# A change to a kernel

A Trainium2 kernel in Tile for eight cores. Each change is traced through the code before it is run; then its result is given, and at the end why.

## The inputs

From the reference program:

~~~python
kernel_name = 'mk_macaron_d1_jaxref_r8_440fea'
~~~

The reference program's inputs, by name, type and shape, before any split over the cores:

~~~text
L0_attn_x: bfloat16 [8, 256, 256]
L0_attn_Wq: bfloat16 [256, 256]
L0_attn_bq: bfloat16 [256]
L0_attn_Wk: bfloat16 [64, 256]
L0_attn_bk: bfloat16 [64]
L0_attn_Wv: bfloat16 [64, 256]
L0_attn_bv: bfloat16 [64]
L0_attn_Wo: bfloat16 [256, 256]
L0_attn_bo: bfloat16 [256]
L0_attn_q_gain: bfloat16 [16]
L0_ffn_router_w: bfloat16 [8, 256]
L0_ffn_gate_w: bfloat16 [8, 512, 256]
L0_ffn_up_w: bfloat16 [8, 512, 256]
L0_ffn_down_w: bfloat16 [8, 256, 512]
~~~

## The kernel

This version passes the check below. Parts that the changes do not touch are left out, as marked.

~~~python
import numpy as np
import concourse.bass as bass
import concourse.tile as tile
from concourse import mybir
from concourse.masks import make_identity
BF = mybir.dt.bfloat16
F32 = mybir.dt.float32
I32 = mybir.dt.int32
ALU = mybir.AluOpType
ACT = mybir.ActivationFunctionType
AX = mybir.AxisListType
NE, I, H, S = 8, 512, 256, 256
NH, NKV, HD = 16, 4, 16
NC = 4
LN_EPS = 1e-5
RMS_EPS = 1.1920929e-07
TOP_P = 0.9
# ... lines 18 to 36 left out
class Buf:
    def __init__(self, plan, make, tag=None):
        self.plan, self.make, self.tag = plan, make, tag
        self._t = None
        self.writers, self.readers, self.users = [], [], 0
        self.held = False
# ... lines 43 to 52 left out
ORDER = ("DMA", "SEND", "PE", "DVE", "ACT", "POOL")
HOLD = 0.6
SLACK = 0.25
class Plan:
    def __init__(self, slots):
        self.ops, self.slots, self.prio = [], slots, 0
    def buf(self, make, tag=None):
        return Buf(self, make, tag)
    def op(self, eng, dur, fn, r=(), w=(), after=(), name=""):
# ... lines 62 to 64 left out
        o.fn, o.prio, o.seq, o.name = fn, self.prio, len(self.ops), name
        deps = {id(a): a for a in after}
# ... lines 67 to 72 left out
        o.deps = list(deps.values())
        o.bufs = list({id(b): b for b in (*r, *w)}.values())
        for b in o.bufs:
            b.users += 1
        for b in r:
            b.readers.append(o)
        for b in w:
            if b.readers:
                b.readers, b.writers = [], []
            b.writers.append(o)
        o.end = None
        self.ops.append(o)
# ... lines 85 to 90 stand in the diff
                d.kids.append(o)
        avail = {e: 0.0 for e in ORDER}
        pool = {e: [] for e in ORDER}
        slots = dict(self.slots)
        returns = []
        def enter(o):
            for e in o.alts or (o.eng,):
                pool[e].append(o)
        for o in self.ops:
            if o.ndep == 0:
                enter(o)
        t, done, order = 0.0, 0, []
        while done < len(self.ops):
# ... lines 104 to 107 left out
            for e in ORDER:
# ... lines 109 to 137 left out
                for b in o.bufs:
# ... lines 139 to 142 left out
                    if b.tag and b.users == 0:
                        returns.append((o.end + LAT[e], b.tag))
                for k in o.kids:
                    lat = 0.0 if (k.eng == e == "PE") else 0.12 if k.eng == e else LAT[e]
                    k.ready = max(k.ready, o.end + lat)
                    k.ndep -= 1
                    if k.ndep == 0:
                        enter(k)
            if not progress:
# ... lines 152 to 160 stand in the diff
    return sum(max(c, 8) * 0.000513 + 0.0015 for c in cols)
def dve(n, rate=1.0):
    return 0.063 + n / 960.0 / rate
def act(n):
    return 0.055 + n / 1200.0
def pl(n):
    return 0.1 + n * 0.0022
def kernel(tc, ins, outs):
    nc = tc.nc
    x_d = ins["L0_attn_x"]
    gw, uw, dw = ins["L0_ffn_gate_w"], ins["L0_ffn_up_w"], ins["L0_ffn_down_w"]
    rw = ins["L0_ffn_router_w"]
    out = outs[0]
# ... lines 174 to 185 stand in the diff
        def sb(name, shape, dt=F32):
            cnt[0] += 1
            n = f"{name}_{cnt[0]}"
            return P.buf(lambda: cp.tile(shape, dt, name=n))
        def at(name, shape, dt=F32):
            return P.buf(lambda: pa.tile(shape, dt, name=name, tag="at"), "at")
        def gu(name, shape, dt=F32):
            return P.buf(lambda: pg.tile(shape, dt, name=name, tag="gu"), "gu")
        def ff(name):
            return P.buf(lambda: fp.tile([128, 4, 128], BF, name=name, tag=name), name)
        op = P.op
        def copy(n, dst, src, r, w, name="", first="DVE", rate=2):
            eng = ("DVE", "ACT") if first == "DVE" else ("ACT", "DVE")
            cost = {"DVE": dve(n, rate), "ACT": act(n)}
            op(eng, [cost[e] for e in eng],
               lambda e: V.tensor_copy(out=dst(), in_=src()) if e == "DVE" else A.copy(out=dst(), in_=src()), r=r, w=w, name=name)
        wg_n, wu_n = [sb("wg_n", [128, 1, H], BF), sb("wg_r", [128, 3, H], BF)], [sb("wu_n", [128, 1, H], BF), sb("wu_r", [128, 3, H], BF)]
        wd_n = sb("wd_n", [128, 2, I], BF)
        xin = sb("xin", [128, 2, H], BF)
# ... lines 205 to 237 left out
        for us, buf in arrive:
            op("DMA", us - last_at, lambda: None, w=[buf])
            last_at = us
        tie = lambda: tab[:, 0:64].rearrange("p (a b) -> p a b", a=NE)
        rope = lambda: tab[:, 64:128].rearrange("p (t c) -> p t c", t=2)
        A.preload_act_table_set("exp_and_others")
# ... lines 244 to 249 stand in the diff
        op("DVE", 0.06, lambda: V.memset(mhalf[:], -0.5), w=[mhalf])
        mw = [sb(f"mw{c}", [128, 768], BF) for c in range(NC)]
        W = [cp.tile([128, NE, 768], BF, name=f"W{c}") for c in range(NC)]
        Wgu = [P.buf(None) for _ in range(NC)]
        Wd = [P.buf(None) for _ in range(NC)]
# ... lines 255 to 261 stand in the diff
            inc = cc.remote_dma_broadcast_einops(dst, src, remote_sem=sem, repeat="R p f -> S p R f")
            waits.append((sem, inc, dst))
        def flush():
            for sem, inc, dst in waits:
                cc.wait_inc(sem, inc, acquire=[dst])
            waits.clear()
        sends = []
        def prep(c, lo, hi, sem, wbufs, us):
            tp = gu("tpw", [128, 6, 128], BF)
            for k in range(lo // 256, hi // 256):
                for hc in range(2):
                    if k < 2:
                        b = (wg_n, wu_n)[k][min(c, 1)]
                        src = lambda b=b, hc=hc: b[:, max(c - 1, 0), hc * 128:(hc + 1) * 128]
                    else:
                        b = wd_n
                        src = lambda hc=hc: wd_n[:, hc, c * 128:(c + 1) * 128]
                    op("PE", 0.107, lambda k=k, hc=hc, src=src: T.transpose(tp[:, 2 * k + hc, :], src(), ident[:]),
                       r=[b, ident], w=[tp], name="tpw")
            n = hi - lo
            mwb = P.buf(None)
            copy(n, lambda: mw[c][:, lo:hi], lambda: tp[:, lo // 128:hi // 128, :].rearrange("p a b -> p (a b)"), [tp], [mwb], "mw",
                 "DVE" if c == 0 else "ACT")
            sends.append(op("POOL", 0.05, lambda: send(W[c][:, :, lo:hi], mw[c][:, lo:hi], sem), r=[mwb], after=sends[-1:], name="send"))
            o = op("SEND", us, lambda: None, after=sends[-1:], w=wbufs, name="arrive")
            return o
        op("SEND", 0.5, lambda: None)
        prep(0, 0, 512, cc.sems[NC + 2], [Wgu[0]], 3.5)
# ... lines 290 to 296 stand in the diff
        cmask = sb("cmask", [128, 4, 128], BF)
        cmaskT = sb("cmaskT", [128, 4, 128], BF)
        qpad = [sb(f"qpad{t}", [128, 4, 4, 32], BF) for t in range(2)]
        kpad = [sb(f"kpad{t}", [128, 4, 32], BF) for t in range(2)]
        vaug = [sb(f"vaug{t}", [128, 4, 17], BF) for t in range(2)]
        sqb = [sb(f"sqb{t}", [128, 20, 17]) for t in range(2)]
        def memsets():
            G.memset(cmask[:], 0.0)
            G.affine_select(out=cmask[:], in_=cmask[:], pattern=[[0, 4], [-1, 128]],
                            compare_op=ALU.is_ge, fill=-30000.0, base=0, channel_multiplier=1)
            G.memset(cmaskT[:], 0.0)
            G.affine_select(out=cmaskT[:], in_=cmaskT[:], pattern=[[0, 4], [1, 128]],
                            compare_op=ALU.is_ge, fill=-30000.0, base=0, channel_multiplier=-1)
# ... lines 310 to 316 left out
        P.prio = 0
        rwT = sb("rwT", [128, 2, 8], BF)
        tpr = at("tpr", [128, 2, 8], BF)
        def f():
            for hc in range(2):
                T.transpose(tpr[:, hc, :], rwn[:, hc * 128:(hc + 1) * 128], ident[0:8, 0:8])
        op("PE", 0.13, f, r=[rwn, ident], w=[tpr])
        op("DVE", dve(16), lambda: V.tensor_copy(out=rwT[:], in_=tpr[:]), r=[tpr], w=[rwT])
        srw = sb("srw", [128, 8])
        srp = at("srp", [128, 8])
        def f():
            for hc in range(2):
                T.matmul(srp[:], lhsT=ones[:], rhs=rwT[:, hc, :], start=(hc == 0), stop=(hc == 1))
        op("PE", 0.06, f, r=[ones, rwT], w=[srp])
        op("DVE", dve(8), lambda: V.tensor_copy(out=srw[:], in_=srp[:]), r=[srp], w=[srw])
        def newton(n, rr, r2, v, rrv, r2v, vv, gain=None):
            d = dve(n)
            op("DVE", d, lambda: V.tensor_scalar(out=rrv().bitcast(I32), in0=vv().bitcast(I32), scalar1=-0.5,
                                                 scalar2=MAGIC, op0=ALU.mult, op1=ALU.add), r=[v], w=[rr], name="nw")
            for it in range(2):
                op("DVE", d, lambda: V.tensor_tensor(out=r2v(), in0=rrv(), in1=rrv(), op=ALU.mult), r=[rr], w=[r2], name="nw")
                op("DVE", d, lambda: V.scalar_tensor_tensor(out=r2v(), in0=r2v(), scalar=-0.5, in1=vv(), op0=ALU.mult, op1=ALU.mult),
                   r=[r2, v], w=[r2], name="nw")
                if it == 1 and gain:
                    op(("POOL", "DVE"), (pl(n), d), lambda e: (G if e == "POOL" else V).tensor_tensor(out=rrv(), in0=rrv(), in1=gain[:], op=ALU.mult),
# ... lines 342 to 351 stand in the diff
                    T.transpose(tp[:, hc, :], xn[:, hc * 128:(hc + 1) * 128], ident[:])
            op("PE", pe(128, 128), f, r=[xn, ident], w=[tp], name="tpx")
            xT = sb(f"xT{tag}{t}", [128, 2, 128], BF)
            copy(256, lambda: xT[:], lambda: tp[:], [tp], [xT], "xT")
            return xT
        def ln_transposed(src, tag, t):
            st, mv, rs = sb("lnst", [128, 6]), sb("lnmv", [128, 2]), sb("lnrs", [128, 1])
            op("DVE", dve(256), lambda: V.bn_stats(out=st[:], in_=src[:]), r=[src], w=[st], name="bn")
            op("DVE", 0.08, lambda: V.bn_aggr(out=mv[:], in_=st[:]), r=[st], w=[mv])
            op("DVE", 0.065, lambda: V.tensor_scalar(out=rs[:], in0=mv[:, 1:2], scalar1=LN_EPS, scalar2=None, op0=ALU.add),
# ... lines 362 to 368 stand in the diff
            for t in range(n):
                op("ACT", 0.25, lambda t=t: A.activation(out=pr[:, t], in_=lgv()[:, t], func=ACT.Exp, bias=mx[:, t:t + 1],
                                                        scale=1.0, accum_out=sm[:, t:t + 1]), r=[lg, mx], w=[pr, sm])
            pj = lambda: pr[:].unsqueeze(2).to_broadcast([128, n, NE, NE])
# ... lines 373 to 410 stand in the diff
                for t in range(2):
                    for hc in range(2):
                        T.transpose(tp[:, t, hc, :], xin[:, t, hc * 128:(hc + 1) * 128], ident[:])
            op("PE", 0.43, f, r=[xin, ident], w=[tp], name="tpraw")
            xr = sb("xr", [128, 2, 2, 128], BF)
            copy(512, lambda: xr[:], lambda: tp[:], [tp], [xr], "xr", "ACT")
            st, mv, rs = sb("lnst1", [128, 2, 6]), sb("lnmv1", [128, 2, 2]), sb("lnrs1", [128, 2])
            r2, ve = sb("lnr2", [128, 2]), sb("lnve", [128, 2])
            for t in range(2):
                op("DVE", dve(256), lambda t=t: V.bn_stats(out=st[:, t], in_=xin[:, t, :]), r=[xin], w=[st])
            for t in range(2):
                op("DVE", 0.08, lambda t=t: V.bn_aggr(out=mv[:, t], in_=st[:, t]), r=[st], w=[mv])
            op("DVE", dve(2), lambda: V.tensor_scalar(out=ve[:], in0=mv[:, :, 1], scalar1=LN_EPS, scalar2=None, op0=ALU.add), r=[mv], w=[ve])
            newton(2, rs, r2, ve, lambda: rs[:], lambda: r2[:], lambda: ve[:])
            lg = at("lg", [128, 2, 8])
            def f():
                for t in range(2):
                    for hc in range(2):
# ... lines 429 to 442 stand in the diff
            xb = sb("xb", [128, H], BF)
            op("ACT", act(300), lambda: A.copy(out=xb[:], in_=src[:]), r=[src], w=[xb], name="xb")
            op("DVE", 0.08, lambda: V.bn_aggr(out=mv[:], in_=st[:]), r=[st], w=[mv])
            op("DVE", 0.065, lambda: V.tensor_scalar(out=rs[:], in0=mv[:, 1:2], scalar1=LN_EPS, scalar2=None, op0=ALU.add),
               r=[mv], w=[rs])
            op("POOL", 0.5, lambda: G.tensor_tensor(out=rs[:], in0=rs[:], in1=mhalf[:], op=ALU.pow), r=[rs, mhalf], w=[rs])
            tp = at("tpraw", [128, 2, 128], BF)
            def f():
                for hc in range(2):
                    T.transpose(tp[:, hc, :], xb[:, hc * 128:(hc + 1) * 128], ident[:])
            op("PE", pe(128, 128), f, r=[xb, ident], w=[tp], name="tpraw")
            xr = sb("xr", [128, 2, 128], BF)
            copy(256, lambda: xr[:], lambda: tp[:], [tp], [xr], "xr", "ACT")
            lg = at("lg", [128, 1, 8])
            def f():
                for hc in range(2):
                    T.matmul(lg[:, 0], lhsT=xr[:, hc, :], rhs=rwT[:, hc, :], start=(hc == 0), stop=(hc == 1))
            op("PE", 0.06, f, r=[xr, rwT], w=[lg], name="lg")
            ms, lt = sb("ms", [128, 1, 8]), sb("lt", [128, 1, 8])
            op("DVE", dve(8), lambda: V.tensor_scalar(out=ms[:, 0], in0=srw[:], scalar1=mv[:, 0:1], scalar2=None, op0=ALU.mult),
               r=[srw, mv], w=[ms])
# ... lines 464 to 520 stand in the diff
                        T.transpose(tp[:, hc, r, :], wq_n[:, r, hc * 128:(hc + 1) * 128], ident[:])
# ... lines 522 to 528 stand in the diff
                        T.transpose(tp2[:, hc, r, :], wo_n[:, r, hc * 128:(hc + 1) * 128], ident[:])
            op("PE", 0.27, f, r=[wo_n, ident], w=[tp2])
            op("ACT", act(512), lambda: A.copy(out=woT[:], in_=tp2[:].rearrange("p a b c -> p a (b c)")), r=[tp2], w=[woT])
            op("DVE", 0.07, lambda: V.memset(gaink[:], 4.0), w=[gaink])
            op("DVE", 0.08, lambda: V.tensor_copy(out=gaink[:, 0:16], in_=gain_bf[:]), r=[gain_bf, gaink], w=[gaink])
        def attention(src, dst, t):
            nk = t + 1
            hT = ln_transposed(src, "a", t)
            qT, qT2 = sb("qT", [128, 4, 128], BF), sb("qTm", [128, 4, 128], BF)
            qkv = at("qkv", [128, 384])
            def f():
                for hc in range(2):
                    T.matmul(qkv[:], lhsT=hT[:, hc, :], rhs=wqkvT[:, hc, :], start=(hc == 0), stop=False)
                T.matmul(qkv[:], lhsT=ones[0:1, :], rhs=bqkv[:], start=False, stop=True)
# ... lines 543 to 550 left out
            op("DVE", dve(320), lambda: V.tensor_tensor(out=ta[:], in0=qk(), in1=rp(0, 16), op=ALU.mult), r=[qkv, tab], w=[ta], name="ta")
            op("DVE", dve(340), lambda: V.tensor_reduce(out=ss[:], in_=sq[:], axis=AX.X, op=ALU.add), r=[sq], w=[ss], name="ss")
            newton(20, rr, r2, ss, lambda: rr[:], lambda: r2[:], lambda: ss[:], gaink)
            op("DVE", dve(160), lambda: V.tensor_tensor(out=tb[:, :, 0:8], in0=qk()[:, :, 8:16], in1=rp(16, 24), op=ALU.mult),
               r=[qkv, tab], w=[tb], name="tb")
            op("DVE", dve(160), lambda: V.tensor_tensor(out=tb[:, :, 8:16], in0=qk()[:, :, 0:8], in1=rp(24, 32), op=ALU.mult),
               r=[qkv, tab], w=[tb], name="tb")
            op("DVE", dve(320), lambda: V.tensor_tensor(out=ta[:], in0=ta[:], in1=tb[:], op=ALU.add), r=[ta, tb], w=[ta], name="rope")
            op("ACT", act(64), lambda: A.copy(out=vaug[t][:, :, 0:16], in_=qkv[:, 320:384].rearrange("p (a b) -> p a b", a=4)),
               r=[qkv], w=[vaug[t]], name="v")
            op("DVE", dve(64), lambda: V.tensor_tensor(out=kpad[t][:, :, 0:16], in0=ta[:, 16:20, :],
                                                      in1=rr[:, 16:20].unsqueeze(2).to_broadcast([128, 4, 16]), op=ALU.mult),
               r=[ta, rr], w=[kpad[t]], name="kpad")
            for r in range(4):
                op("DVE", dve(64), lambda r=r: V.tensor_tensor(
                    out=qpad[t][:, r, :, 0:16],
                    in0=ta[:, 0:16, :].rearrange("p (g r) d -> p r g d", g=4)[:, r],
                    in1=rr[:, 0:16].rearrange("p (g r) -> p r g", g=4)[:, r].unsqueeze(2).to_broadcast([128, 4, 16]), op=ALU.mult),
                   r=[ta, rr], w=[qpad[t]], name="qpad")
            tp = at("tpq", [128, 5, 128], BF)
            def f():
                T.transpose(tp[:, 4, :], kpad[t][:].rearrange("p a b -> p (a b)"), ident[:])
                for r in range(4):
                    T.transpose(tp[:, r, :], qpad[t][:, r].rearrange("p a b -> p (a b)"), ident[:])
            op("PE", pe(*[128] * 5), f, r=[qpad[t], kpad[t], ident], w=[tp], name="tpq")
            copy(128, lambda: kT[0][:, t * 128:(t + 1) * 128], lambda: tp[:, 4, :], [tp], [kTh[t]], "kT")
            copy(512, lambda: qT[:], lambda: tp[:, 0:4, :], [tp], [qT], "qT", "ACT")
            mx = sb("amx", [128, 4, 4])
# ... lines 579 to 585 stand in the diff
                        for j in range(nr):
                            T.matmul(sps[:, j, :], lhsT=qT[32 * g:32 * g + 32, rp_ + j, :],
                                     rhs=kT[0][32 * g:32 * g + 32, 0:nk * 128],
                                     start=False, stop=(j == nr - 1), skip_group_check=True)
                    op("PE", pe(nr * 128, 512), f, r=[qT, *kTh[:nk], cmask, ident], w=[sps], name="sps")
                    op("DVE", dve(512), lambda g=g, rp_=rp_, sps=sps: V.tensor_reduce(out=mx[:, g, rp_:rp_ + nr], in_=sps[:], axis=AX.X, op=ALU.max),
                       r=[sps], w=[mx], name="max")
            op("DVE", dve(16), lambda: V.tensor_scalar(out=qpad[t][:, :, :, 16].rearrange("p r g -> p g r"), in0=mx[:], scalar1=-1.0,
                                                      scalar2=None, op0=ALU.mult), r=[mx, qpad[t]], w=[qpad[t]], name="negmax")
            tp2 = at("tpq2", [128, 4, 128], BF)
            def f():
                for r in range(4):
                    T.transpose(tp2[:, r, :], qpad[t][:, r].rearrange("p a b -> p (a b)"), ident[:])
# ... lines 599 to 601 left out
            for g in range(4):
                for kt in reversed(range(nk)):
                    sps = at("spt", [128, 4, 128])
                    by_pe = kt == t and g >= 2
                    def f(g=g, kt=kt, sps=sps, by_pe=by_pe):
                        if by_pe:
                            T.matmul(sps[:], lhsT=ident[:], rhs=cmaskT[:], start=True, stop=False)
                        T.matmul(sps[:], lhsT=kT[0][32 * g:32 * g + 32, kt * 128:(kt + 1) * 128], rhs=qT2[32 * g:32 * g + 32],
                                 start=not by_pe, stop=True)
# ... lines 611 to 613 left out
                    if kt == t and not by_pe:
                        op("POOL", 0.58, lambda pt=pt: G.affine_select(out=pt[:], in_=pt[:], pattern=[[0, 4], [1, 128]],
                                                                      compare_op=ALU.is_ge, fill=0.0, base=0, channel_multiplier=-1),
                           r=[pt], w=[pt], name="aff")
                    pts[g, kt] = pt
            ops = at("ops", [128, 16, 17])
            for g in range(4):
                def f(g=g):
                    for r in range(4):
                        for kt in range(nk):
                            T.matmul(ops[:, 4 * g + r, :], lhsT=pts[g, kt][:, r, :], rhs=vaug[kt][:, g, :],
                                     start=(kt == 0), stop=(kt == nk - 1))
# ... lines 626 to 628 left out
            op("DVE", dve(256), lambda: V.tensor_tensor(out=on[:], in0=ops[:, :, 0:16], in1=rec[:].unsqueeze(2).to_broadcast([128, 16, 16]),
                                                       op=ALU.mult), r=[ops, rec], w=[on], name="on")
            tp3 = at("tpo", [128, 2, 128], BF)
            def f():
                for ec in range(2):
                    T.transpose(tp3[:, ec, :], on[:, ec * 8:(ec + 1) * 8, :].rearrange("p a b -> p (a b)"), ident[:])
            op("PE", pe(128, 128), f, r=[on, ident], w=[tp3], name="tpo")
            oT = sb("oT", [128, 2, 128], BF)
            copy(256, lambda: oT[:], lambda: tp3[:], [tp3], [oT], "oT")
            yps = at("yps", [128, 256])
            def f():
                T.matmul(yps[:], lhsT=ones[0:1, :], rhs=bo[:], start=True, stop=False)
                for ec in range(2):
                    T.matmul(yps[:], lhsT=oT[:, ec, :], rhs=woT[:, ec, :], start=False, stop=(ec == 1))
            op("PE", pe(256, 256, 256), f, r=[oT, woT, ones, bo], w=[yps], name="yps")
            op("DVE", dve(256), lambda: V.tensor_tensor(out=dst[:], in0=yps[:], in1=src[:], op=ALU.add), r=[yps, src], w=[dst], name="x2")
# ... lines 645 to 677 stand in the diff
        col.__exit__(None, None, None)
~~~

## The check

Each version is built for the chip and then run in the instruction-level simulator with its race detector on. The run must end, and the outputs must be finite and agree with the reference within bounds. A version can fail by a data race, a semaphore race, a deadlock, NaN or inf, wrong values, a read of memory that it has not written, or a refusal by the build. The simulator fills memory that was never written with NaN and refuses most reads of bytes that still belong to an earlier tile. Tile gives a tile its slot at its first write; tiles of one tag take their slots in the order in which the code first writes them, while other ready work may be reordered; a deadlock over slots is found when the kernel is built. The race detector takes semaphore waits and drains, with what follows from them, as order. Queue order serves between TensorE's matmuls and transposes, except in the row-tile case below; on another engine it does not order a compute instruction's write after an earlier compute instruction's read, whatever the distance. It also counts as data races, when nothing orders them, two engines on one PSUM bank and 32-partition quadrant, reads included; two matmuls from different row tiles of one tiling mode into one bank and quadrant; and two Pool instructions in which different Q7 cores both read or both write the same 16 partitions, the cores being counted from each operand's start partition. A wait on an engine's compute instruction covers its earlier compute instructions. Most reads of SBUF or PSUM bytes last written under another tensor's name are refused, padding included.

## Change 1, to the kernel above

~~~diff
--- before.py
+++ after.py
@@ -85,6 +85,7 @@
         return o
     def run(self):
         for o in self.ops:
+            o.deps = [d for d in o.deps if d.end is None]
             o.kids, o.ndep, o.ready = [], len(o.deps), 0.0
         for o in self.ops:
             for d in o.deps:
@@ -152,9 +153,9 @@
                 nxt = [a for a in avail.values() if a > t + 1e-9]
                 nxt += [o.ready for p in pool.values() for o in p if o.ready > t + 1e-9]
                 nxt += [r[0] for r in returns if r[0] > t + 1e-9]
-                assert nxt, "plan: no op can run"
+                assert nxt, ("plan: no op can run", slots, [(e, o.name, [b.tag for b in o.bufs if b.tag and not b.held]) for e in ORDER for o in pool[e]])
                 t = min(nxt)
-        self.order = order
+        self.order, self.ops = order, []
         for o in order:
             o.fn(o.eng) if o.alts else o.fn()
 def pe(*cols):
@@ -174,12 +175,12 @@
     rt = _rope_table().reshape(2, 128, 32).transpose(1, 0, 2).reshape(128, 64)
     tab_d = nc.inline_tensor(np.ascontiguousarray(np.concatenate([_tie_table(), rt], axis=1)), name="tab")
     V, A, G, T = nc.vector, nc.scalar, nc.gpsimd, nc.tensor
-    P = Plan({"gu": 4, "at": 3, "th": 6, "ub": 6, "sg": 6, "a": 6})
+    P = Plan({"gu": 3, "at": 4, "th": 6, "ub": 6, "sg": 6, "a": 6})
     with (
         tc.sbuf_pool(name="const", bufs=1) as cp,
         tc.sbuf_pool(name="ffn", bufs=6) as fp,
-        tc.psum_pool(name="gu", bufs=4) as pg,
-        tc.psum_pool(name="at", bufs=3) as pa,
+        tc.psum_pool(name="gu", bufs=3) as pg,
+        tc.psum_pool(name="at", bufs=4) as pa,
         tc.psum_pool(name="acc", bufs=1) as pacc,
     ):
         cnt = [0]
@@ -244,6 +245,16 @@
         op("ACT", 1.4, lambda: None)
         ident = sb("ident", [128, 128], BF)
         op("POOL", 1.6, lambda: make_identity(nc, ident[:]), w=[ident])
+        upper = sb("upper", [128, 128], BF)
+        slot = [sb(f"slot{k}", [128, 128], BF) for k in range(2)]
+        def f():
+            G.memset(upper[:], 1.0)
+            G.affine_select(out=upper[:], in_=upper[:], pattern=[[1, 128]], compare_op=ALU.is_gt, fill=0.0,
+                            base=0, channel_multiplier=-1)
+            for k in range(2):
+                G.iota(slot[k][:], pattern=[[1, 128]], base=1 + 128 * k, channel_multiplier=0,
+                       allow_small_or_imprecise_dtypes=True)
+        op("POOL", 1.2, f, w=[upper, *slot], after=[])
         ones = sb("ones", [128, 128], BF)
         op("DVE", 0.15, lambda: V.memset(ones[:], 1.0), w=[ones])
         mhalf = sb("mhalf", [128, 1])
@@ -255,7 +266,7 @@
         every = [cp.tile([128, 8, H], BF, name=f"every{t}") for t in range(2)]
         everyb = [P.buf(None) for _ in range(2)]
         col = tc.collective(replica_groups=[list(range(8))],
-                            shared_outs=[w[:] for w in W] + [e[:] for e in every], sems=NC + 3)
+                            shared_outs=[w[:] for w in W] + [e[:] for e in every], sems=NC + 4)
         cc = col.__enter__()
         waits = []
         def send(dst, src, sem):
@@ -290,7 +301,11 @@
         prep(0, 512, 768, cc.sems[0], [Wd[0]], 1.46)
         for c in range(1, NC):
             P.prio = 0 if c == 1 else 5
-            prep(c, 0, 768, cc.sems[c], [Wgu[c], Wd[c]], 4.4)
+            if c < NC - 1:
+                prep(c, 0, 768, cc.sems[c], [Wgu[c], Wd[c]], 4.4)
+            else:
+                prep(c, 0, 512, cc.sems[c], [Wgu[c]], 2.95)
+                prep(c, 512, 768, cc.sems[NC + 3], [Wd[c]], 1.46)
         arr = op("POOL", 0.0, flush, after=sends, name="flush")
         W_ready = arr
         P.prio = 1
@@ -342,10 +357,13 @@
                        r=[rr, gain], w=[rr], name="nwg")
                 op("DVE", d, lambda: V.scalar_tensor_tensor(out=rrv(), in0=r2v(), scalar=1.5, in1=rrv(), op0=ALU.add, op1=ALU.mult),
                    r=[r2, rr], w=[rr], name="nw")
-        def ln_apply(src, srcv, mv, mvv, rs, rsv, tag, t):
+        def normalise(src, srcv, mv, mvv, rs, rsv):
             xn = sb("xn", [128, H], BF)
             op("DVE", dve(256), lambda: V.tensor_scalar(out=xn[:], in0=srcv(), scalar1=mvv(), scalar2=rsv(),
                                                         op0=ALU.subtract, op1=ALU.mult), r=[src, mv, rs], w=[xn], name="xn")
+            return xn
+        def ln_apply(src, srcv, mv, mvv, rs, rsv, tag, t):
+            xn = normalise(src, srcv, mv, mvv, rs, rsv)
             tp = at("tpx", [128, 2, 128], BF)
             def f():
                 for hc in range(2):
@@ -362,7 +380,7 @@
                r=[mv], w=[rs])
             op("POOL", 0.5, lambda: G.tensor_tensor(out=rs[:], in0=rs[:], in1=mhalf[:], op=ALU.pow), r=[rs, mhalf], w=[rs])
             return ln_apply(src, lambda: src[:], mv, lambda: mv[:, 0:1], rs, lambda: rs[:, 0:1], tag, t)
-        def router(lg, lgv, xTs, tag, ts):
+        def router(lg, lgv, ts):
             n = len(ts)
             mx, pr, sm = sb("rmx", [128, n]), sb("pe", [128, n, 8]), sb("sm", [128, n])
             op("DVE", dve(8 * n), lambda: V.tensor_reduce(out=mx[:], in_=lgv(), axis=AX.X, op=ALU.max, negate=True), r=[lg], w=[mx])
@@ -373,38 +391,168 @@
             lj = lambda: lgv().unsqueeze(2).to_broadcast([128, n, NE, NE])
             li = lambda: lgv().unsqueeze(3).to_broadcast([128, n, NE, NE])
             df, ex, rc, thr = sb("df", [128, n, NE, NE]), sb("ex", [128, n, NE]), sb("rc", [128, n]), sb("thr", [128, n])
-            kp, wgt = sb("kp", [128, n, NE]), sb("wgt", [128, n, 8], BF)
             op("DVE", dve(64 * n), lambda: V.tensor_tensor(out=df[:], in0=lj(), in1=li(), op=ALU.subtract), r=[lg], w=[df])
             op("DVE", dve(64 * n), lambda: V.tensor_tensor(out=df[:], in0=df[:], in1=tie().unsqueeze(1).to_broadcast([128, n, NE, NE]),
                                                           op=ALU.is_gt), r=[df, tab], w=[df])
             op("DVE", dve(64 * n), lambda: V.tensor_tensor(out=df[:], in0=df[:], in1=pj(), op=ALU.mult), r=[df, pr], w=[df])
             op("DVE", dve(64 * n), lambda: V.tensor_reduce(out=ex[:], in_=df[:], axis=AX.X, op=ALU.add), r=[df], w=[ex])
+            op("DVE", dve(n), lambda: V.tensor_scalar(out=thr[:], in0=sm[:], scalar1=TOP_P, scalar2=None, op0=ALU.mult), r=[sm], w=[thr])
             op("DVE", dve(n), lambda: V.reciprocal(out=rc[:], in_=sm[:]), r=[sm], w=[rc])
-            op("DVE", dve(n), lambda: V.tensor_scalar(out=thr[:], in0=sm[:], scalar1=TOP_P, scalar2=None, op0=ALU.mult), r=[sm], w=[thr])
+            keep, wq = [], []
             for t in range(n):
-                op("DVE", 0.13, lambda t=t: V.scalar_tensor_tensor(out=kp[:, t], in0=ex[:, t], scalar=thr[:, t:t + 1],
-                                                                  in1=pr[:, t], op0=ALU.is_le, op1=ALU.mult), r=[ex, thr, pr], w=[kp])
+                k = sb("keep", [128, NE], BF)
+                op("DVE", 0.08, lambda t=t, k=k: V.tensor_scalar(out=k[:], in0=ex[:, t], scalar1=thr[:, t:t + 1], scalar2=None,
+                                                                op0=ALU.is_le), r=[ex, thr], w=[k])
+                keep.append(k)
+            late = []
             for t in range(n):
-                op("DVE", 0.13, lambda t=t: V.tensor_scalar(out=wgt[:, t], in0=kp[:, t], scalar1=rc[:, t:t + 1], scalar2=0.25,
-                                                           op0=ALU.mult, op1=ALU.mult), r=[kp, rc], w=[wgt])
-            res = []
-            for t in range(n):
-                xw = [sb(f"xw{tag}{ts[t]}", [128, 4, 2, 128], BF) for _ in range(2)]
-                for eh in range(2):
-                    wps = at("wps", [128, 4, 128])
-                    def f(t=t, eh=eh, wps=wps):
+                w_ = sb("wq", [128, NE])
+                kp = sb("kp", [128, NE])
+                def g(t=t, w_=w_, kp=kp):
+                    op("DVE", 0.08, lambda: V.scalar_tensor_tensor(out=kp[:], in0=ex[:, t], scalar=thr[:, t:t + 1], in1=pr[:, t],
+                                                                  op0=ALU.is_le, op1=ALU.mult), r=[ex, thr, pr], w=[kp])
+                    op("DVE", 0.08, lambda: V.tensor_scalar(out=w_[:], in0=kp[:], scalar1=rc[:, t:t + 1], scalar2=0.25,
+                                                           op0=ALU.mult, op1=ALU.mult), r=[kp, rc], w=[w_])
+                late.append(g)
+                wq.append(w_)
+            return keep, wq, late
+        Pt = [[sb(f"P{t}{eh}", [128, 4, 128], BF) for eh in range(2)] for t in range(2)]
+        Pw = [[sb(f"Pw{t}{eh}", [128, 4, 128], BF) for eh in range(2)] for t in range(2)]
+        PT = [sb(f"PT{eh}", [128, 4, 2, 128], BF) for eh in range(2)]
+        xg = [[sb(f"xg{eh}{hc}", [128, 4, 128], BF) for hc in range(2)] for eh in range(2)]
+        ysb = [sb(f"ysb{e}", [128, H], BF) for e in range(NE)]
+        def positions(keep, t, prev):
+            ps = at("pos", [128, NE])
+            def f():
+                T.matmul(ps[:], lhsT=upper[:], rhs=keep[:], start=True, stop=prev is None)
+                if prev is not None:
+                    T.matmul(ps[:], lhsT=ones[:], rhs=prev[:], start=False, stop=True)
+            op("PE", 0.08, f, r=[upper, keep, ones] + ([prev] if prev is not None else []), w=[ps], name="pos")
+            v = sb("v", [128, NE])
+            op("DVE", 0.08, lambda: V.scalar_tensor_tensor(out=v[:], in0=ps[:], scalar=1.0, in1=keep[:], op0=ALU.add, op1=ALU.mult),
+               r=[ps, keep], w=[v], name="v")
+            return v
+        def overflow_flag(keep):
+            ps = at("cnt", [1, NE])
+            def f():
+                for t in range(2):
+                    T.matmul(ps[:], lhsT=ones[:, 0:1], rhs=keep[t][:], start=(t == 0), stop=(t == 1))
+            op("PE", 0.08, f, r=[ones, *keep], w=[ps], name="cnt")
+            m, fl = sb("cmax", [1, 1]), sb("flag", [1, 1], I32)
+            op("DVE", 0.08, lambda: V.tensor_reduce(out=m[:], in_=ps[:], axis=AX.X, op=ALU.max), r=[ps], w=[m])
+            op("DVE", 0.08, lambda: V.tensor_scalar(out=fl[:], in0=m[:], scalar1=128.5, scalar2=None, op0=ALU.is_gt), r=[m], w=[fl])
+            return fl
+        def one_hot(v, t, k):
+            for eh in range(2):
+                def f(eh=eh):
+                    for j in range(4):
+                        V.tensor_scalar(out=Pt[t][eh][:, j, :], in0=slot[k][:], scalar1=v[:, eh * 4 + j:eh * 4 + j + 1], scalar2=None,
+                                        op0=ALU.is_equal)
+                op("DVE", 0.4, f, r=[v, slot[k]], w=[Pt[t][eh]], name="P")
+        def one_hot_weighted(v, wq, t, k):
+            for eh in range(2):
+                def f(eh=eh):
+                    for j in range(4):
+                        e = eh * 4 + j
+                        V.tensor_scalar(out=Pw[t][eh][:, j, :], in0=slot[k][:], scalar1=v[:, e:e + 1], scalar2=wq[:, e:e + 1],
+                                        op0=ALU.is_equal, op1=ALU.mult)
+                op("DVE", 0.4, f, r=[v, wq, slot[k]], w=[Pw[t][eh]], name="Pw")
+        def gather_tokens(xn):
+            for eh in range(2):
+                for hc in range(2):
+                    ps = gu("xgp", [128, 512])
+                    def f(eh=eh, hc=hc, ps=ps):
+                        for t in range(2):
+                            T.matmul(ps[:], lhsT=xn[t][:, hc * 128:(hc + 1) * 128], rhs=Pt[t][eh][:].rearrange("p a b -> p (a b)"),
+                                     start=(t == 0), stop=(t == 1))
+                    op("PE", pe(512, 512), f, r=[*xn, Pt[0][eh], Pt[1][eh]], w=[ps], name="gat")
+                    copy(512, lambda eh=eh, hc=hc: xg[eh][hc][:].rearrange("p a b -> p (a b)"), lambda ps=ps: ps[:], [ps], [xg[eh][hc]], "xg",
+                         "ACT" if hc == 0 else "DVE", 1)
+        def transpose_weights():
+            for eh in range(2):
+                tp = gu("tpP", [128, 4, 2, 128], BF)
+                for t in range(2):
+                    def f(eh=eh, t=t, tp=tp):
                         for j in range(4):
-                            e = eh * 4 + j
-                            T.matmul(wps[:, j, :], lhsT=wgt[:, t, e:e + 1].to_broadcast([128, 128]), rhs=ident[:],
-                                     start=True, stop=True)
-                    op("PE", pe(*[128] * 4), f, r=[wgt, ident], w=[wps], name="wps")
-                    wb = sb("wb", [128, 4, 128], BF)
-                    copy(512, lambda wb=wb: wb[:], lambda wps=wps: wps[:], [wps], [wb], "wb", "ACT", 1)
-                    op("DVE", dve(1024, 2), lambda t=t, eh=eh, xw=xw, wb=wb: V.tensor_tensor(
-                        out=xw[eh][:], in0=xTs[t][:].unsqueeze(1).to_broadcast([128, 4, 2, 128]),
-                        in1=wb[:].unsqueeze(2).to_broadcast([128, 4, 2, 128]), op=ALU.mult), r=[xTs[t], wb], w=[xw[eh]], name="xw")
-                res.append((xTs[t], xw))
-            return res
+                            T.transpose(tp[:, j, t, :], Pw[t][eh][:, j, :], ident[:])
+                    op("PE", pe(*[128] * 4), f, r=[Pw[t][eh], ident], w=[tp], name="tpP")
+                copy(1024, lambda eh=eh: PT[eh][:], lambda tp=tp: tp[:], [tp], [PT[eh]], "PT")
+        class Experts:
+            def __init__(self, tag, major, spare=False):
+                self.tag = tag
+                self.accb = at("acc" + tag, [128, 2, 256]) if spare else P.buf(lambda: pacc.tile([128, 2, 256], F32, name="acc" + tag, tag="acc"))
+                self.y = {}
+                self.count = [0] * NE
+                self.first = True
+                self.scattered = 0
+                for unit in major:
+                    self.unit(unit)
+            def unit(self, unit):
+                g, u = gu("g", [128, 4, 128]), gu("u", [128, 4, 128])
+                th, ub, sg, a = ff("th"), ff("ub"), ff("sg"), ff("a")
+                cs = sorted({c for e, c in unit})
+                ehs = sorted({e // 4 for e, c in unit})
+                src = [xg[eh][hc] for eh in ehs for hc in range(2)]
+                def mm(dst, off):
+                    for j, (e, c) in enumerate(unit):
+                        for hc in range(2):
+                            T.matmul(dst[:, j, :], lhsT=W[c][:, e, off + hc * 128:off + (hc + 1) * 128],
+                                     rhs=xg[e // 4][hc][:, e % 4, :], start=(hc == 0), stop=(hc == 1))
+                wr = [Wgu[c] for c in cs]
+                op("PE", pe(*[128] * 8), lambda: mm(g, 0), r=wr + src, w=[g], after=[W_ready], name="g")
+                op("ACT", act(512), lambda: A.activation(out=th[:], in_=g[:], func=ACT.Tanh, scale=0.5), r=[g], w=[th], name="th")
+                op("PE", pe(*[128] * 8), lambda: mm(u, 256), r=wr + src, w=[u], name="u")
+                copy(512, lambda: ub[:], lambda: u[:], [u], [ub], "ub", "ACT", 1)
+                op("DVE", dve(512), lambda: V.scalar_tensor_tensor(out=sg[:], in0=th[:], scalar=1.0, in1=g[:],
+                                                                   op0=ALU.add, op1=ALU.mult), r=[th, g], w=[sg], name="sg")
+                op(("DVE", "POOL"), (dve(512, 2), 1.12), lambda e: (V if e == "DVE" else G).tensor_tensor(out=a[:], in0=sg[:], in1=ub[:], op=ALU.mult),
+                   r=[sg, ub], w=[a], name="a")
+                pairs = sorted({e // 2 for e, c in unit})
+                for p in pairs:
+                    if p not in self.y:
+                        self.y[p] = at("y", [128, 2, H])
+                def down():
+                    for j, (e, c) in enumerate(unit):
+                        k = self.count[e]
+                        self.count[e] += 1
+                        T.matmul(self.y[e // 2][:, e % 2, :], lhsT=a[:, j, :], rhs=W[c][:, e, 512:768],
+                                 start=(k == 0 and self.count[e ^ 1] == 0), stop=(k == NC - 1), skip_group_check=True)
+                op("PE", pe(*[256] * 4), down, r=[a] + [Wd[c] for c in cs], w=[self.y[p] for p in pairs], name="down")
+                for e, c in unit:
+                    self.left = getattr(self, "left", [NC] * NE)
+                    self.left[e] -= 1
+                    if self.left[e] == 0:
+                        self.finish(e)
+            def finish(self, e):
+                y = self.y[e // 2]
+                copy(256, lambda: ysb[e][:], lambda: y[:, e % 2, :], [y], [ysb[e]], "ysb", "ACT" if e % 2 else "DVE", 1)
+                self.scattered += 1
+                last = self.scattered == NE
+                def f():
+                    for t in range(2):
+                        T.matmul(self.accb[:, t, :], lhsT=PT[e // 4][:, e % 4, t, :], rhs=ysb[e][:],
+                                 start=self.first, stop=last, skip_group_check=True)
+                        self.first = False
+                op("PE", pe(256, 256), f, r=[PT[e // 4], ysb[e]], w=[self.accb], name="scat")
+            def add(self, src, srcv, dst, dstv, t):
+                op("DVE", dve(256), lambda: V.tensor_tensor(out=dstv(), in0=self.accb[:, t, :], in1=srcv(), op=ALU.add),
+                   r=[self.accb, src], w=[dst], name=f"fin{self.tag}{t}")
+        CHUNKED = [[(eh * 4 + j, c) for j in range(4)] for c in range(NC) for eh in range(2)]
+        BY_EXPERT = [[(e, c) for c in range(NC)] for e in range(NE)]
+        def overflow(tag, flag, vs, wqs, xn, res):
+            over = nc.values_load(flag[0:1, 0:1], min_val=0, max_val=1)
+            with tc.If(over > 0):
+                P.prio = 0
+                for t in range(2):
+                    one_hot(vs[t], t, 1)
+                gather_tokens(xn)
+                for t in range(2):
+                    one_hot_weighted(vs[t], wqs[t], t, 1)
+                transpose_weights()
+                ex = Experts(tag, BY_EXPERT, True)
+                for t in range(2):
+                    ex.add(res[t], lambda t=t: res[t][:], res[t], lambda t=t: res[t][:], t)
+                P.run()
         def ffn1_pre():
             tp = at("tpraw", [128, 2, 2, 128], BF)
             def f():
@@ -429,14 +577,14 @@
                         T.matmul(lg[:, t], lhsT=xr[:, t, hc, :], rhs=rwT[:, hc, :], start=(hc == 0), stop=(hc == 1))
             op("PE", 0.12, f, r=[xr, rwT], w=[lg], name="lg")
             lt = sb("lt", [128, 2, 8])
-            xTs = [ln_apply(xin, lambda t=t: xin[:, t, :], mv, lambda t=t: mv[:, t, 0:1], rs, lambda t=t: rs[:, t:t + 1], "f1", t)
-                   for t in range(2)]
+            xn = [normalise(xin, lambda t=t: xin[:, t, :], mv, lambda t=t: mv[:, t, 0:1], rs, lambda t=t: rs[:, t:t + 1])
+                  for t in range(2)]
             op("DVE", dve(16), lambda: V.tensor_tensor(out=lt[:], in0=srw[:].unsqueeze(1).to_broadcast([128, 2, 8]),
                                                       in1=mv[:, :, 0:1].to_broadcast([128, 2, 8]), op=ALU.mult), r=[srw, mv], w=[lt])
             op("DVE", dve(16), lambda: V.tensor_tensor(out=lt[:], in0=lg[:], in1=lt[:], op=ALU.subtract), r=[lg, lt], w=[lt])
             op("DVE", dve(16), lambda: V.tensor_tensor(out=lt[:], in0=lt[:], in1=rs[:].unsqueeze(2).to_broadcast([128, 2, 8]),
                                                       op=ALU.mult), r=[lt, rs], w=[lt])
-            return router(lt, lambda: lt[:], xTs, "f1", (0, 1))
+            return xn, router(lt, lambda: lt[:], (0, 1))
         def ffn2_pre(src, t):
             st, mv, rs = sb("lnst", [128, 6]), sb("lnmv", [128, 2]), sb("lnrs", [128, 1])
             op("DVE", dve(256), lambda: V.bn_stats(out=st[:], in_=src[:]), r=[src], w=[st], name="bn")
@@ -464,57 +612,16 @@
             op("DVE", dve(8), lambda: V.tensor_tensor(out=lt[:], in0=lg[:], in1=ms[:], op=ALU.subtract), r=[lg, ms], w=[lt])
             op("DVE", dve(8), lambda: V.tensor_scalar(out=lt[:], in0=lt[:], scalar1=rs[:, 0:1], scalar2=None, op0=ALU.mult),
                r=[lt, rs], w=[lt])
-            xT = ln_apply(src, lambda: src[:], mv, lambda: mv[:, 0:1], rs, lambda: rs[:, 0:1], "f2", t)
-            return router(lt, lambda: lt[:], [xT], "f2", (t,))[0]
-        acc_t = {}
-        class Ffn:
-            def __init__(self, tag):
-                self.tag = tag
-                self.bufs = [P.buf(None) for _ in range(2)]
-                self.first = True
-                self.left = [2 * NC, 2 * NC]
-            def down(self, a, t, c, eh):
-                if self.tag not in acc_t:
-                    acc_t[self.tag] = pacc.tile([128, 2, 256], F32, name="acc" + self.tag, tag="acc")
-                acc = acc_t[self.tag]
-                self.left[t] -= 1
-                for j in range(4):
-                    T.matmul(acc[:, t, :], lhsT=a[:, j, :], rhs=W[c][:, eh * 4 + j, 512:768],
-                             start=self.first, stop=(self.left[t] == 0 and j == 3), skip_group_check=True)
-                    self.first = False
-            def unit(self, pre, t, c, eh, after=()):
-                xT, xw = pre
-                g, u = gu("g", [128, 4, 128]), gu("u", [128, 4, 128])
-                th, ub, sg, a = ff("th"), ff("ub"), ff("sg"), ff("a")
-                def f():
-                    for j in range(4):
-                        for hc in range(2):
-                            T.matmul(g[:, j, :], lhsT=W[c][:, eh * 4 + j, hc * 128:(hc + 1) * 128],
-                                     rhs=xT[:, hc, :], start=(hc == 0), stop=(hc == 1))
-                op("PE", pe(*[128] * 8), f, r=[Wgu[c], xT], w=[g], after=after, name=f"g{self.tag}{t}{c}{eh}")
-                op("ACT", act(512), lambda: A.activation(out=th[:], in_=g[:], func=ACT.Tanh, scale=0.5), r=[g], w=[th], name="th")
-                def f():
-                    for j in range(4):
-                        for hc in range(2):
-                            T.matmul(u[:, j, :], lhsT=W[c][:, eh * 4 + j, 256 + hc * 128:256 + (hc + 1) * 128],
-                                     rhs=xw[eh][:, j, hc, :], start=(hc == 0), stop=(hc == 1))
-                op("PE", pe(*[128] * 8), f, r=[Wgu[c], xw[eh]], w=[u], name="u")
-                copy(512, lambda: ub[:], lambda: u[:], [u], [ub], "ub", "ACT", 1)
-                op("DVE", dve(512), lambda: V.scalar_tensor_tensor(out=sg[:], in0=th[:], scalar=1.0, in1=g[:],
-                                                                   op0=ALU.add, op1=ALU.mult), r=[th, g], w=[sg], name="sg")
-                op(("DVE", "POOL"), (dve(512, 2), 1.12), lambda e: (V if e == "DVE" else G).tensor_tensor(out=a[:], in0=sg[:], in1=ub[:], op=ALU.mult),
-                   r=[sg, ub], w=[a], name="a")
-                op("PE", pe(*[256] * 4), lambda: self.down(a, t, c, eh), r=[a, Wd[c]], w=[self.bufs[t]], name="down")
-            def finish(self, src, srcv, dst, t):
-                op("DVE", dve(256), lambda: V.tensor_tensor(out=dst[:], in0=acc_t[self.tag][:, t, :], in1=srcv(), op=ALU.add),
-                   r=[self.bufs[t], src], w=[dst], name=f"fin{self.tag}{t}")
+            xn = normalise(src, lambda: src[:], mv, lambda: mv[:, 0:1], rs, lambda: rs[:, 0:1])
+            keep, wq, late = router(lt, lambda: lt[:], (t,))
+            return xn, keep[0], wq[0], late[0]
         kT = [sb("kT", [128, 256], BF)]
         kTh = [P.buf(None) for _ in range(2)]
         wqkvT = sb("wqkvT", [128, 2, 384], BF)
         woT = sb("woT", [128, 2, 256], BF)
         gaink = sb("gaink", [128, 20])
         def attn_weights():
-            tp = at("tpwa", [128, 2, 3, 128], BF)
+            tp = gu("tpwa", [128, 2, 3, 128], BF)
             def f():
                 for hc in range(2):
                     for r in range(2):
@@ -522,7 +629,7 @@
                     T.transpose(tp[:, hc, 2, :], wkv_n[:, hc * 128:(hc + 1) * 128], ident[:])
             op("PE", 0.4, f, r=[wq_n, wkv_n, ident], w=[tp])
             op("ACT", act(768), lambda: A.copy(out=wqkvT[:], in_=tp[:].rearrange("p a b c -> p a (b c)")), r=[tp], w=[wqkvT])
-            tp2 = at("tpwo", [128, 2, 2, 128], BF)
+            tp2 = gu("tpwo", [128, 2, 2, 128], BF)
             def f():
                 for hc in range(2):
                     for r in range(2):
@@ -579,7 +686,7 @@
             nr = 4 // nk
             for g in range(4):
                 for rp_ in range(0, 4, nr):
-                    sps = at("sps", [128, nr, nk * 128])
+                    sps = gu("sps", [128, nr, nk * 128])
                     def f(g=g, rp_=rp_, sps=sps):
                         T.matmul(sps[:, :, t * 128:(t + 1) * 128], lhsT=ident[:], rhs=cmask[:, 0:nr, :],
                                  start=True, stop=False, skip_group_check=True)
@@ -645,33 +752,62 @@
         x1 = [sb(f"x1_{t}", [128, H]) for t in range(2)]
         x2 = [sb(f"x2_{t}", [128, H]) for t in range(2)]
         mine = [sb(f"mine{t}", [128, H], BF) for t in range(2)]
-        pre1 = ffn1_pre()
-        f1, f2 = Ffn("f1"), Ffn("f2")
-        arrived = [W_ready]
-        P.prio = 10
-        attn_weights()
-        for t in range(2):
-            P.prio = 10 + 20 * t
-            for c in range(NC):
-                for eh in range(2):
-                    f1.unit(pre1[t], t, c, eh, arrived)
-            f1.finish(xin, lambda t=t: xin[:, t, :], x1[t], t)
-        P.prio = 20
-        attention(x1[0], x2[0], 0)
-        pre20 = ffn2_pre(x2[0], 0)
-        P.prio = 31
-        attention(x1[1], x2[1], 1)
-        pre21 = ffn2_pre(x2[1], 1)
-        def gather(t):
+        def send_out(t):
             op("POOL", 0.05, lambda: (send(every[t][:], mine[t][:], cc.sems[NC + t]), flush()), r=[mine[t]], name="gather")
-        for t, pre in ((0, pre20), (1, pre21)):
-            P.prio = 40 + t
-            for c in range(NC):
-                for eh in range(2):
-                    f2.unit(pre, t, c, eh, [] if t else [f1_last for f1_last in f1.bufs[1].readers])
-            f2.finish(x2[t], lambda t=t: x2[t][:], mine[t], t)
-            gather(t)
         with tc.manual_schedule(engines={mybir.EngineType.PE, mybir.EngineType.Activation, mybir.EngineType.DVE, mybir.EngineType.Pool}):
+            P.prio = 0
+            xn, (keep, wq, late) = ffn1_pre()
+            v = [positions(keep[t], t, keep[0] if t else None) for t in range(2)]
+            for t in range(2):
+                one_hot(v[t], t, 0)
+            gather_tokens(xn)
+            P.prio = 1
+            for g in late:
+                g()
+            for t in range(2):
+                one_hot_weighted(v[t], wq[t], t, 0)
+            P.prio = 2
+            transpose_weights()
+            flag = overflow_flag(keep)
+            x32 = [sb(f"x32_{t}", [128, H]) for t in range(2)]
+            for t in range(2):
+                op("POOL", 0.6, lambda t=t: G.tensor_copy(out=x32[t][:], in_=xin[:, t, :]), r=[xin], w=[x32[t]], after=[W_ready])
+            P.prio = 10
+            f1 = Experts("f1", CHUNKED)
+            P.prio = 12
+            attn_weights()
+            P.run()
+            overflow("o1", flag, v, wq, xn, x32)
+            P.prio = 20
+            for t in range(2):
+                f1.add(x32[t], lambda t=t: x32[t][:], x1[t], lambda t=t: x1[t][:], t)
+            pre = []
+            for t in range(2):
+                P.prio = 20 + t
+                attention(x1[t], x2[t], t)
+                pre.append(ffn2_pre(x2[t], t))
+            xn, keep, wq, late = zip(*pre)
+            v = []
+            for t in range(2):
+                P.prio = 20 + t
+                v.append(positions(keep[t], t, keep[0] if t else None))
+                one_hot(v[t], t, 0)
+            gather_tokens(xn)
+            P.prio = 23
+            for g in late:
+                g()
+            for t in range(2):
+                one_hot_weighted(v[t], wq[t], t, 0)
+            P.prio = 31
+            transpose_weights()
+            flag = overflow_flag(keep)
+            P.prio = 30
+            f2 = Experts("f2", BY_EXPERT)
+            P.run()
+            overflow("o2", flag, v, wq, xn, x2)
+            for t in range(2):
+                f2.add(x2[t], lambda t=t: x2[t][:], mine[t], lambda t=t: mine[t][:], t)
+                send_out(t)
             P.run()
         for t in range(2):
             nc.sync.dma_start(out=out[:, t * 128:(t + 1) * 128, :].rearrange("r p h -> p r h"), in_=every[t][:])
~~~

### Trace

1. Diff in order.
- `run`: deps that already have an `end` are dropped; `self.ops` is emptied after each plan; the assert message grows.
- Pools: gu 4→3 banks, at 3→4, acc 1.
- New `upper` and `slot[0..1]`, bf16 [128,128], on Pool.
- `sems` goes from NC+3 to NC+4; chunk 3 is sent in two pieces.
- `ln_apply` is split into `normalise`; `router` returns keep masks, weights and deferred ops.
- New `Pt`, `Pw`, `PT`, `xg`, `ysb`, positions, flag, gather, `Experts`, `overflow`.
- `tpwa`, `tpwo`, `sps` move to gu; the old `Ffn` goes.
- The driver has three kinds of run: the main plans, the bodies of two `If`s, and the tail.

2. Several runs. Could an op of run 2 wait on an op of run 1 that never enters the new list? `o.deps = [d for d in o.deps if d.end is None]` removes it, and every op of run 1 has been given an end because the loop runs until `done` reaches `len(self.ops)`. Slot counts restart with `slots = dict(self.slots)`. Is a tagged buffer still held at a run border? The y tiles end with `finish`, and `cnt`, `pos`, `lg` with their DVE readers, all in the same run. Main `accb` is untagged; spare `accb` is read by `ex.add` before the inner `P.run()`. None crosses.

3. Banks: 3+4+1 = 8. Sizes: `tpP` is 4·2·128·2 = 2048 bytes, y and acc 2·256·4 = 2048, xgp 512·4 = 2048, `sps` nr·nk·128·4 = 2048, `tpwa` 1536. Each fits one 2 KiB bank.

4. Semaphores. Indices used: 0..3 for chunks, NC+0 and NC+1 for the final gather, NC+2 for chunk 0's gate/up, NC+3 for chunk 3's down. That is 0..7, eight in all, and `sems=NC + 4` is 8. `prep(c, 512, 768, ...)` runs k=2 only, takes `wd_n`, writes `tp[:, 4:6]` and copies `tp[:, 4:6]`; nothing unwritten is read. `flush` is after all six sends and clears `waits`, so `send_out` waits for its own send only.

5. Indices. `upper` keeps 1 where i−p > 0, so `ps[i]` counts earlier kept tokens, and for t=1 `ones` adds tile 0's whole count. v = (ps+1)·keep gives 1..256, or 0 when dropped. Slots hold 1..128 and 129..256. Is 255 exact in bf16? Integers up to 256 are, with eight significant bits. A dropped token's 0 matches no slot. Who writes `upper` and `slot` before use? The Pool op, listed in `w`; readers list them in `r`.

6. Gather: out[h, (j,slot)] = Σ_tok xn[tok,h]·Pt[tok,(j,slot)], K=128, N=512. Empty slots give zeros, hence g=u=0 and a=0, not NaN. Scatter: `PT[slot, j, t, tok]` as lhsT and `ysb[slot, h]` as rhs give [tok, h]. The weight kp·rc·0.25 moved from the input of u to the scatter; u is linear, so the product agrees up to bf16 rounding.

7. Written bits for y, `CHUNKED`. First emitted unit, e=0..3: e=0, k=0, count[1]=0, start True clears the bank; the other three chunks add. e=1, k=0, count[0]=1, start False: columns 256..511 have clear bits, so it overwrites. e=2 starts bank 1 the same way. Middle chunk: k=1, adds. Last: k=3, stop. Counts are taken at emission, so unit reordering does no harm.
`BY_EXPERT`: e=0 makes four matmuls, then its copy reads y; e=1's `down` writes a buffer with a reader and so depends on that copy. With count[0]=4 its start is False and the upper columns are overwritten first, then accumulated. The Trainium skill's PSUM page allows exactly this: start only on the first group in the bank, disjoint columns.

8. acc: `self.first` is True for the first emitted t=0 matmul; t=1 then overwrites clear columns; later experts add. f1 and f2 share the one acc bank. f2's first scatter needs the second gather, which needs both attentions, which need both `f1.add` reads. So the earlier tile is done.

9. Slot deadlock? At: `CHUNKED` needs four y tiles for its whole length, exactly four slots. `cnt`, `pos` and `lg` are transient and need no y to finish; the scatter uses acc. In the overflow, spare acc takes one and y at most the others; `BY_EXPERT` ends them pair by pair. Gu: could three g tiles starve u? A g tile leaves once th and sg exist, with six sg slots; of eight units at most two g would then remain, leaving one bank for u. The mirrored case with u and six ub slots ends the same. `tpP` for two halves may sit on two banks while tile 1's `Pw` is pending; `sps` and `xgp` still have the third, and each frees by its own reader. The slot-choosing lines of `run` (109 to 137) are left out.

10. `u` lacks `after=[W_ready]`; only g has it. Could u be emitted before `flush` and read W before arrival? u needs `xg`, which follows LN, router, positions, one-hot and gather, and it has priority 10 against the sends' 0 and 5. In its own unit g has the lower sequence number. Flush needs only the weight transposes, six copies and six short Pool ops. The printed costs make the early emission unlikely, though not excluded by a dependency.

11. Overflow. flag = max count > 128.5, int32 on partition 0, written in the run before `values_load`. Taken: slots 129..256 gather the remaining tokens, all of Pt, Pw, PT, xg and ysb are rewritten, and the result is added in place to x32 or x2, after which the main acc is added. Not taken: x32 and x2 stay. The branch holds no send, so cores that differ in the flag do not mispair semaphores. After the `If`, readers of x32 have it written either way. Whether the builder takes an `If` inside `manual_schedule` is not shown.

12. Operand rules. Pool touches only SBUF, `upper`, `slot`, x32 and a among it. No DVE op has two PSUM inputs: v takes ps and keep, `add` takes acc and an SBUF residual. Two scalars in `Pw` are both fp32. PSUM writes are fp32 matmuls or contiguous 128-element bf16 transposes. ACT and DVE both copy halves of one y bank; Tile orders same-bank pairs.

13. Names: `late` closures bind t, w_, kp by default; `zip(*pre)` yields tuples that `overflow_flag` and `gather_tokens` unpack. Space: xw, wb and transposed x go; about 23 KiB of new tiles replace more than that.

14. Weighing. No certain fault follows from the printed lines. The riskiest new access is the second half of y and acc written without start, closed by `start=(k == 0 and self.count[e ^ 1] == 0)` evaluated at emission. Remaining doubt lies in the builder's treatment of the conditional, the hidden scheduler lines, and u before flush. The forecast is a pass.

Verdict before the run: it passes the check (chance of passing: 68 in 100).

### Result

The version passed the check.

## Why change 1 passed

A near version deadlocked:

~~~text
concourse.bass_interp.DeadlockException: Deadlock detected!
Tile acco1_895 (needed by I-735, BassTileConditionalBlock from kernel.py::547) is waiting for a slot of tag 'acc' of pool 'acc' (bufs=1); all of that tag's slots are held by accf1_684.
If the tiles on a line above must be live at the same time, raise bufs= for their tag or give some of them another tag.
Core 0, ins I-1076, InstTensorTensor from kernel.py::541 deadlocked waiting for instruction I-1073, InstTensorTensor from kernel.py::541 to complete in instruction I-1076
[cut]
~~~

From that version to this one:

~~~diff
--- before.py
+++ after.py
@@ -478,9 +478,8 @@
                     op("PE", pe(*[128] * 4), f, r=[Pw[t][eh], ident], w=[tp], name="tpP")
                 copy(1024, lambda eh=eh: PT[eh][:], lambda tp=tp: tp[:], [tp], [PT[eh]], "PT")
-        acc_t = {}
         class Experts:
-            def __init__(self, tag, major):
+            def __init__(self, tag, major, spare=False):
                 self.tag = tag
-                self.accb = P.buf(None)
+                self.accb = at("acc" + tag, [128, 2, 256]) if spare else P.buf(lambda: pacc.tile([128, 2, 256], F32, name="acc" + tag, tag="acc"))
                 self.y = {}
                 self.count = [0] * NE
@@ -531,13 +530,11 @@
                 last = self.scattered == NE
                 def f():
-                    if self.tag not in acc_t:
-                        acc_t[self.tag] = pacc.tile([128, 2, 256], F32, name="acc" + self.tag, tag="acc")
                     for t in range(2):
-                        T.matmul(acc_t[self.tag][:, t, :], lhsT=PT[e // 4][:, e % 4, t, :], rhs=ysb[e][:],
+                        T.matmul(self.accb[:, t, :], lhsT=PT[e // 4][:, e % 4, t, :], rhs=ysb[e][:],
                                  start=self.first, stop=last, skip_group_check=True)
                         self.first = False
                 op("PE", pe(256, 256), f, r=[PT[e // 4], ysb[e]], w=[self.accb], name="scat")
             def add(self, src, srcv, dst, dstv, t):
-                op("DVE", dve(256), lambda: V.tensor_tensor(out=dstv(), in0=acc_t[self.tag][:, t, :], in1=srcv(), op=ALU.add),
+                op("DVE", dve(256), lambda: V.tensor_tensor(out=dstv(), in0=self.accb[:, t, :], in1=srcv(), op=ALU.add),
                    r=[self.accb, src], w=[dst], name=f"fin{self.tag}{t}")
         CHUNKED = [[(eh * 4 + j, c) for j in range(4)] for c in range(NC) for eh in range(2)]
@@ -553,5 +550,5 @@
                     one_hot_weighted(vs[t], wqs[t], t, 1)
                 transpose_weights()
-                ex = Experts(tag, BY_EXPERT)
+                ex = Experts(tag, BY_EXPERT, True)
                 for t in range(2):
                     ex.add(res[t], lambda t=t: res[t][:], res[t], lambda t=t: res[t][:], t)
~~~

The easiest place to break was the accumulator bank at the overflow branch. `accf1` is still live there: its scatters run before `overflow("o1", ...)`, and its readers, the two `f1.add` ops, come after it. Pool `acc` has `bufs=1`.

The near version made the branch's accumulator with the same `pacc.tile(..., tag="acc")`. Its message says so: `acco1_895`, needed by the conditional block I-735, waits for tag 'acc', whose only slot `accf1_684` holds. The block is scheduled as one unit. It could not start until `accf1` was released, and that release needs the adds behind it. By the hunk headers, line 541, from which the TensorTensor instructions I-1073 and I-1076 come, is the op in `add`; the message does not say whether each is an add of the branch or one after it.

Here `Experts(tag, BY_EXPERT, True)` takes `at("acc" + tag, [128, 2, 256]) if spare`, from the four-bank `at` pool. No `at` tile of the run before is awaiting a reader after the branch. In `BY_EXPERT` a y pair is freed by its two `ysb` copies, which need no further `at` bank, so one bank for the spare accumulator leaves enough. `ex.add` is queued before the inner `P.run()`, so the spare bank is read inside the branch. The result goes into `x32`, not into the live accumulator.

The rule comes from the message, with the code fixing the counts: tiles live at once need as many slots.

On a chip. No chip run of this version is shown, and a pass in the simulator leaves that open.

The trace in hindsight. The forecast was right. Step 9 decided it, with "spare acc takes one and y at most the others". The trace did not say why a spare was needed: step 2 treats the main accumulator as "untagged" in the plan and leaves aside that its Tile tag `acc` has one slot, held across the branch. Its named riskiest access, the unstarted half of y and acc, is sound but is not where the near version broke. Two details are loose: in step 14 the quoted `start=` expression guards y only, while acc is guarded by `self.first`, as step 8 says; and step 12's "128-element", taken for the whole kernel, overlooks the unchanged `tpr`, whose transposes write eight contiguous elements, an even run that is safe as well.

Steps 2, 7 and 9 lean on left-out lines of `op` and `run`. The pass settles for this build the doubts about an `If` inside `manual_schedule`, the slot order, and u before `flush`; other schedules were not run.

To carry over. When a conditional block is put between an accumulator's last write and its reader, list the tiles live across the block and check that each tile made inside has a slot in a pool that those do not exhaust.
